# Second-norm, query and gate stages of the attention pipeline moved one batch earlier, with the hand-over into the mLSTM phase rearranged

A Trainium2 kernel in raw Bass, reviewed for correctness before it was run.

## The reference

~~~python
import numpy as np
import jax
import jax.numpy as jnp
def _softmax(x, axis=-1):
    return jax.nn.softmax(x, axis=axis)
def _gelu(x):
    return jax.nn.gelu(x, approximate=True)
def _silu(x):
    return jax.nn.silu(x)
def _sigmoid(x):
    return jax.nn.sigmoid(x)
def _layernorm(x, axis=-1, eps=1e-05):
    m = jnp.mean(x, axis=axis, keepdims=True)
    v = jnp.var(x, axis=axis, keepdims=True)
    return (x - m) / jnp.sqrt(v + eps)
def _scatter_add(tgt, idx, src, axis=0):
    return tgt.at[idx].add(src)
def _segment_sum(src, seg, n):
    return jax.ops.segment_sum(src, seg, n)
kernel_name = 'mk_decoder_preln_d1_seqx_r4_e81e9e'
def setup_inputs(seed: int=0):
    np.random.seed(seed)
    _w = jnp.asarray
    def _rec_inputs():
        import jax
        import jax.numpy as jnp
        _rk = jax.random.key(seed)
        x = -0.0002928 + 1 * jax.random.normal(jax.random.fold_in(_rk, 1), (16, 256, 256), jnp.float32)
        _lenS = 256 - jax.random.randint(jax.random.fold_in(_rk, 7), (16,), 0, max(1, 256 // 4) + 1, jnp.int32)
        _lenS2 = 256 - jax.random.randint(jax.random.fold_in(_rk, 8), (16,), 0, max(1, 256 // 4) + 1, jnp.int32)
        _ctx_1024P = jax.random.normal(jax.random.fold_in(_rk, 11), (16, 16, 256), jnp.float32)
        _ctx_1024c = jax.random.dirichlet(jax.random.fold_in(_rk, 511), 0.3 * jnp.ones((16,), jnp.float32), (16, 256))
        _ctx_1024t = jnp.einsum('bsk,bkd->bsd', _ctx_1024c, _ctx_1024P)
        _ctx_1024t = _ctx_1024t * jax.lax.rsqrt(jnp.mean(jnp.square(_ctx_1024t)) + 1e-12) * 0.953939
        ctx_1024 = -1.39393e-06 + 0.999914 * (_ctx_1024t + 0.3 * jax.random.normal(jax.random.fold_in(_rk, 611), (16, 256, 256), jnp.float32))
        return (x, ctx_1024)
    x, ctx_1024 = _rec_inputs()
    def _L0_attn_setup():
        import jax, jax.numpy as jnp
        import numpy as np
        key = jax.random.key(seed)
        k1, k2, k3 = jax.random.split(key, 3)
        B, S, D, N = (2, 512, 256, 16)
        H = D // N
        x = jax.random.normal(k1, (B, S, D), dtype=jnp.float32)
        W_qkv = jax.random.normal(k2, (N, D, 3 * H), dtype=jnp.float32) / np.sqrt(D).astype(np.float32)
        W_out = jax.random.normal(k3, (N, H, D), dtype=jnp.float32) / np.sqrt(D).astype(np.float32)
        return {'x': x, 'W_qkv': W_qkv, 'W_out': W_out}
    _L0_attn_all = _L0_attn_setup()
    _L0_attn_in = {k: v for k, v in _L0_attn_all.items() if k in ('W_qkv', 'W_out')}
    del _L0_attn_all
    def _L0_xattn_setup():
        import jax, jax.numpy as jnp
        import numpy as np
        B, S, DIM, NH = (2, 512, 256, 8)
        DH = DIM // NH
        GATE_SOFT_CAP = 15.0
        BACKEND_EPS = 5e-05
        NORM_EPS = 1e-06
        def _mlstm_parallel(q, k, v, i_pre, f_pre):
            log_fg = jax.nn.log_sigmoid(f_pre)
            lf_cs = jnp.cumsum(log_fg, axis=-1)
            lf = jnp.concatenate([jnp.zeros_like(lf_cs[..., :1]), lf_cs], axis=-1)
            log_d = lf[..., 1:, None] - lf[..., None, 1:] + i_pre[..., None, :]
            t_idx = jnp.arange(q.shape[2])
            mask = t_idx[:, None] >= t_idx[None, :]
            log_d = jnp.where(mask, log_d, -jnp.inf)
            m = jnp.max(log_d, axis=-1, keepdims=True)
            d_mat = jnp.exp(log_d - m)
            scores = jnp.einsum('bhtd,bhsd->bhts', q, k) * (1.0 / np.sqrt(DH))
            s_mat = scores * d_mat
            denom = jnp.maximum(jnp.abs(jnp.sum(s_mat, axis=-1, keepdims=True)), jnp.exp(-m)) + BACKEND_EPS
            return jnp.einsum('bhts,bhsd->bhtd', s_mat, v) / denom
        key = jax.random.key(seed)
        kq, kk, kv, kw = jax.random.split(key, 4)
        q = jax.random.normal(kq, (B, S, DIM), dtype=jnp.float32)
        k = jax.random.normal(kk, (B, S, DIM), dtype=jnp.float32)
        v = jax.random.normal(kv, (B, S, DIM), dtype=jnp.float32)
        ifgate_w = 0.02 * jax.random.normal(kw, (2 * NH, 3 * DIM), dtype=jnp.float32)
        ifgate_b = jnp.concatenate([jnp.full((NH,), -10.0, dtype=jnp.float32), jnp.linspace(3.0, 6.0, NH, dtype=jnp.float32)])
        outnorm_w = jnp.zeros((DIM,), dtype=jnp.float32)
        return {'q': q, 'k': k, 'v': v, 'ifgate_w': ifgate_w, 'ifgate_b': ifgate_b, 'outnorm_w': outnorm_w}
    _L0_xattn_all = _L0_xattn_setup()
    _L0_xattn_in = {k: v for k, v in _L0_xattn_all.items() if k in ('ifgate_w', 'ifgate_b', 'outnorm_w')}
    del _L0_xattn_all
    def _L0_ffn_setup():
        import jax, jax.numpy as jnp
        import numpy as np
        D_MODEL = 256
        N_EXPERTS = 8
        TOP_K = 2
        key = jax.random.key(seed)
        k1, k2, k3, k4 = jax.random.split(key, 4)
        B, S, D, E = (4, 512, D_MODEL, N_EXPERTS)
        dff = 4 * D
        lim = float(np.sqrt(6.0 / (D + dff)))
        return {'x': jax.random.normal(k1, (B, S, D), dtype=jnp.float32), 'router_w': jax.random.normal(k2, (D, E), dtype=jnp.float32) * (1.0 / np.sqrt(D)), 'router_b': jnp.zeros((E,), dtype=jnp.float32), 'expert_up': jax.random.uniform(k3, (E, dff, D), dtype=jnp.float32, minval=-lim, maxval=lim), 'expert_down': jax.random.uniform(k4, (E, D, dff), dtype=jnp.float32, minval=-lim, maxval=lim)}
    _L0_ffn_all = _L0_ffn_setup()
    _L0_ffn_in = {k: v for k, v in _L0_ffn_all.items() if k in ('router_w', 'router_b', 'expert_up', 'expert_down')}
    del _L0_ffn_all
    return {'x': x, 'ctx_1024': ctx_1024, 'L0_attn_W_qkv': _L0_attn_in['W_qkv'], 'L0_attn_W_out': _L0_attn_in['W_out'], 'L0_xattn_ifgate_w': _L0_xattn_in['ifgate_w'], 'L0_xattn_ifgate_b': _L0_xattn_in['ifgate_b'], 'L0_xattn_outnorm_w': _L0_xattn_in['outnorm_w'], 'L0_ffn_router_w': _L0_ffn_in['router_w'], 'L0_ffn_router_b': _L0_ffn_in['router_b'], 'L0_ffn_expert_up': _L0_ffn_in['expert_up'], 'L0_ffn_expert_down': _L0_ffn_in['expert_down']}
def reference(x, ctx_1024, L0_attn_W_qkv, L0_attn_W_out, L0_xattn_ifgate_w, L0_xattn_ifgate_b, L0_xattn_outnorm_w, L0_ffn_router_w, L0_ffn_router_b, L0_ffn_expert_up, L0_ffn_expert_down):
    import jax
    import jax.numpy as jnp
    def _L0_attn_ref(x, W_qkv, W_out):
        import jax, jax.numpy as jnp
        import numpy as np
        B, S, D = x.shape
        head_dim = W_qkv.shape[-1] // 3
        qkv = jnp.einsum('bsd,ndh->bnsh', x, W_qkv)
        q, k, v = jnp.split(qkv, 3, axis=-1)
        scale = jnp.asarray(1.0 / np.sqrt(head_dim), dtype=x.dtype)
        attn = jnp.einsum('bnqh,bnkh->bnqk', q, k) * scale
        mask = jnp.asarray(-10000000000.0, dtype=x.dtype) * (1.0 - jnp.tril(jnp.ones((S, S), dtype=x.dtype)))
        attn = jax.nn.softmax(attn + mask, axis=-1)
        out = jnp.einsum('bnqk,bnkh->bnqh', attn, v)
        out = out.reshape(B, -1, S)
        return jnp.einsum('bds,nhd->bsd', out, W_out)
    def _L0_xattn_ref(q, k, v, ifgate_w, ifgate_b, outnorm_w):
        import jax, jax.numpy as jnp
        import numpy as np
        B, S, DIM, NH = (2, 512, 256, 8)
        DH = DIM // NH
        GATE_SOFT_CAP = 15.0
        BACKEND_EPS = 5e-05
        NORM_EPS = 1e-06
        def _mlstm_parallel(q, k, v, i_pre, f_pre):
            log_fg = jax.nn.log_sigmoid(f_pre)
            lf_cs = jnp.cumsum(log_fg, axis=-1)
            lf = jnp.concatenate([jnp.zeros_like(lf_cs[..., :1]), lf_cs], axis=-1)
            log_d = lf[..., 1:, None] - lf[..., None, 1:] + i_pre[..., None, :]
            t_idx = jnp.arange(q.shape[2])
            mask = t_idx[:, None] >= t_idx[None, :]
            log_d = jnp.where(mask, log_d, -jnp.inf)
            m = jnp.max(log_d, axis=-1, keepdims=True)
            d_mat = jnp.exp(log_d - m)
            scores = jnp.einsum('bhtd,bhsd->bhts', q, k) * (1.0 / np.sqrt(DH))
            s_mat = scores * d_mat
            denom = jnp.maximum(jnp.abs(jnp.sum(s_mat, axis=-1, keepdims=True)), jnp.exp(-m)) + BACKEND_EPS
            return jnp.einsum('bhts,bhsd->bhtd', s_mat, v) / denom
        b, s, dim = q.shape
        gate_in = jnp.concatenate([q, k, v], axis=-1)
        pre = gate_in @ ifgate_w.T + ifgate_b
        pre = GATE_SOFT_CAP * jnp.tanh(pre / GATE_SOFT_CAP)
        i_pre = pre[..., :NH].transpose(0, 2, 1)
        f_pre = pre[..., NH:].transpose(0, 2, 1)
        qh = q.reshape(b, s, NH, DH).transpose(0, 2, 1, 3)
        kh = k.reshape(b, s, NH, DH).transpose(0, 2, 1, 3)
        vh = v.reshape(b, s, NH, DH).transpose(0, 2, 1, 3)
        h = _mlstm_parallel(qh, kh, vh, i_pre, f_pre)
        rrms = jax.lax.rsqrt(jnp.mean(h * h, axis=-1, keepdims=True) + NORM_EPS)
        gain = (1.0 + outnorm_w).reshape(1, NH, 1, DH)
        h = h * rrms * gain
        return h.transpose(0, 2, 1, 3).reshape(b, s, dim)
    def _L0_ffn_ref(x, router_w, router_b, expert_up, expert_down):
        import jax, jax.numpy as jnp
        import numpy as np
        D_MODEL = 256
        N_EXPERTS = 8
        TOP_K = 2
        B, S, D = x.shape
        E = expert_up.shape[0]
        x_flat = x.reshape(-1, D)
        logits = x_flat @ router_w + router_b
        probs = jax.nn.softmax(logits, axis=-1)
        top_w, top_idx = jax.lax.top_k(probs, TOP_K)
        comb = jnp.sum(top_w[..., None] * jax.nn.one_hot(top_idx, E, dtype=x.dtype), axis=1)
        output = jnp.zeros_like(x_flat)
        for e in range(E):
            h = jax.nn.gelu(x_flat @ expert_up[e].T, approximate=False)
            out_e = h @ expert_down[e].T
            output = output + comb[:, e:e + 1] * out_e
        return output.reshape(B, S, D)
    x = x + _L0_attn_ref(_layernorm(x, axis=-1), L0_attn_W_qkv, L0_attn_W_out)
    x = x + _L0_xattn_ref(_layernorm(x, axis=-1), ctx_1024, ctx_1024, L0_xattn_ifgate_w, L0_xattn_ifgate_b, L0_xattn_outnorm_w)
    x = x + _L0_ffn_ref(_layernorm(x, axis=-1), L0_ffn_router_w, L0_ffn_router_b, L0_ffn_expert_up, L0_ffn_expert_down)
    return x
_drawn_inputs = setup_inputs
def setup_inputs(seed=0):
    import zlib
    import numpy as np
    out = dict(_drawn_inputs(seed))
    spreads = {'L0_xattn_outnorm_w': (0.0, 0.1), 'L0_ffn_router_b': (0.0, 0.377)}
    factors = {}
    for name, (base, spread) in spreads.items():
        noise = np.random.default_rng([zlib.crc32(name.encode()), seed]).standard_normal(out[name].shape)
        drawn = base * np.exp(spread * noise) if base else spread * noise
        out[name] = jnp.asarray(drawn.astype(out[name].dtype))
    for name, factor in factors.items():
        out[name] = (out[name] * factor).astype(out[name].dtype)
    return out
~~~

## The kernel before

This version passed the check below.

Parts that the change does not touch are left out, as marked.

~~~python
import numpy as np
import concourse.bass as bass
from concourse import mybir
from contextlib import ExitStack
F32 = mybir.dt.float32
BF = mybir.dt.bfloat16
I32 = mybir.dt.int32
ALU = mybir.AluOpType
ACT = mybir.ActivationFunctionType
AX = mybir.AxisListType
B, S, D = 16, 256, 256
NT = B * 2
NH = 16
MH = 8
E = 8
TOK = B * S
NTILE = 71
REG = TOK + 128
XROWS = E * REG + (NTILE - TOK * 2 // 128) * 128
ROW = 260
NEG = -1.0e30
KF1 = 3
NQ = 3
LAG = 9
EARLY = 16
TBATCH = 9
ONES = float(np.array([0x3F803F80], np.uint32).view(np.float32)[0])
# ... lines 28 to 40 left out
        return 1
class Waits:
    def __init__(self, e):
        self.e, self.have = e, {}
    def wait_ge(self, sem, n):
        if n > self.have.get(id(sem), 0):
            self.have[id(sem)] = n
            self.e.wait_ge(sem, n)
def ok(b):
    return 0 <= b < B
ROUND = {
    "tensor": "AX:1 MG:1 S1:0:0 T0:1:0 PV:2 S1:0:1 QK:-1 T0:1:1 S0:0 VX:0 T2:1 GT:15 weights:1:2",
    "vector": "Gp:16 weights:-2:0 weights:-1:1 S1:0:1 X1:4 A6s:4 S0:0 RC:2 weights:1:2 MG:0 AX:0 S1:-1:0 Gs:15 A0s:-3",
    "scalar": "PV:2 A0n:-2 QK:-1 T0:1:1 Gt:13 A6c:4 weights:-2:0 A6n:4 VX:0 T2:1 weights:-1:1 AX:0 GT:15 MG:0 T0:0:0",
    "gpsimd": "weights:0:2 split:0 T0:1:0 A6s:4 T0:1:1 split:0 GT:15 T2:1 A6c:4 A0s:-3",
    "sync": "GT:15 BC:3 AX:1 OT:2 WB:2 XA:2 load:0:0 load:0:1 Go:16 queries:16 decays:16",
}
LIMITS = {"S1": (0, B - 1), "T0": (0, B - 1), "PV": (0, B - 2), "A0s": (0, B - 1), "A0n": (0, B - 1), "QK": (0, B - 1), "A6s": (0, B - 4),
          "A6n": (0, B - 4), "S0": (0, B - 1), "VX": (0, B - 1), "T2": (0, B - 1), "A6c": (0, B - 4), "X1": (0, B - 4), "OT": (0, B - 2), "XA": (0, B - 2),
          "RC": (0, B - 2), "WB": (0, B - 2), "BC": (0, B - 2), "AX": (-2, B), "MG": (0, B)}
def words(line):
    for word in line.split():
        kind, lag, *u = word.split(":")
        yield kind, int(lag), int(u[0]) if u else 0
def attn_steps(engine):
    parts = 0
    for i in range(-4, B + 3):
        for kind, lag, u in words(ROUND[engine]):
            b = i - lag
            if kind == "load":
                if ok(b):
                    yield kind, 2 * b + u, 0
            elif kind == "split":
                if ok(b):
                    yield kind, parts, 0
                    parts += 1
            elif kind not in LIMITS:
                if b == 0:
                    yield kind, u, 0
            elif LIMITS[kind][0] <= b <= LIMITS[kind][1]:
                yield kind, b, u
    yield "GE", 0, 0
    yield "PV", B - 1, 0
    yield "MG", B + 1, 0
    yield "OT", B - 1, 0
    yield "contexts", 0, 0
    yield "queries", 1, 0
    yield "WB", B - 1, 0
    yield "XA", B - 1, 0
    yield "decays", 1, 0
    yield "contexts", 1, 0
    yield "BC", B - 1, 0
def attention_rest():
    z = B - 1
    return {(0, 0): (("X1", z - 2), ("A6s", z - 2), ("RC", z), ("X1", z - 1), ("A6n", z - 2), ("A6c", z - 2)),
            (0, 1): (("A6s", z - 1), ("XQ", z - 2), ("A6n", z - 1), ("A6c", z - 1)), (0, 2): (("X1", z), ("A6s", z)),
            (1, 0): (("GA", z - 2), ("A6n", z)), (1, 1): (("XQ", z - 1), ("A6c", z)), (2, 0): (("XQ", z),), (2, 1): (("GA", z - 1),),
            (3, 0): (("GA", z), ("Gt", 1)), (3, 1): (("GT", 1),), (3, 2): (("Gs", 1),), (4, 2): (("GE", 1),), (5, 0): (("Gp", 1),),
            (5, 1): (("Go", 1),)}
def weight_chunks():
    loads, splits, pend, chunk = {}, {}, [], 32
    for i in range(B):
        new = range(chunk, chunk + (3 if i == B - 1 else 1 if i == 2 else 2))
        chunk = new.stop
        loads[i] = [c for c in new if c > 33]
        pend += new
        for u in range(3):
            if (u != 1 and (i, u) != (0, 0) or i == B - 1) and pend:
                splits.setdefault(i, []).append(pend.pop(0))
    return loads, splits
ORDER = {
    "tensor": "D:0:0 B6:4 R4:5 PV:1:1 S:0:0 rest:0:0 D:0:1 PV:1:2 rest:0:1 D:0:2 B5:3 S:0:1 PV:0:0 rest:0:2 B4:1 S:0:2",
    "vector": "B4x:2 rest:0:0 S:0:0 R5:5 R6:5 rest:0:1 B5s:2 S:0:1 rest:0:2 R2:4 B4:1 first:14 R3:4 S:0:2 R1:3",
    "scalar": "rest:0:2 split:0 B4p:2 D:0:0 B5n:3 split:0 rest:0:0 D:0:1 rest:0:1 split:0 R1:4 B3:1 B5:3 D:0:2",
    "gpsimd": "B4p:2 rest:0:0 sc:0 R6:5 split:0 split:0 sc:0 rest:0:1 sc:0 split:0 rest:0:2 B5s:2",
    "sync": "load:0 rest:0:2 B1:0:1 B1:-1:0 rest:0:0 B4o:2 rest:0:1 row:15",
}
def mlstm_steps(engine):
# ... lines 119 to 121 left out
    for i in range(B):
        for kind, lag, u in words(ORDER[engine]):
            b = i - lag
            if kind == "rest":
                for k, n in rest.get((i, u), ()):
                    yield k, n, 0
            elif kind == "load":
                for c in loads[i]:
                    yield kind, c, 0
            elif kind == "split":
                if splits[i]:
                    yield kind, splits[i].pop(0), 0
# ... lines 134 to 172 left out
def build(nc, x, ctx_in, ctx_t, wqkv, wout, wg, bg, gain, wr, br, wup, wdn, cst, out):
    xs = nc.dram_tensor("xs_scr", (XROWS, ROW), F32, kind="Internal").ap()
    osc = nc.dram_tensor("o_scr", (B, D * S), F32, kind="Internal").ap()
    rsc = nc.dram_tensor("r_scr", (B, 16 * D), F32, kind="Internal").ap()
    qsc = nc.dram_tensor("q_scr", (B, 128, 2048), BF, kind="Internal").ap()
    gsc = nc.dram_tensor("g_scr", (9, 128, 256), BF, kind="Internal").ap()
    st = ExitStack()
    with st:
        def sb(name, shape, dt, c=st):
            return c.enter_context(nc.sbuf_tensor(name, shape, dt))
        def sem(name):
            return st.enter_context(nc.semaphore(name))
        def sig(name, keys, step=1):
            return Signal(sem(name), keys, step)
        pairs = [st.enter_context(nc.psum_tensor(f"pair{i}", [128, 2, 512], F32)) for i in range(4)]
        banks = [pairs[i // 2][:, i % 2, :] for i in range(8)]
        XB = sb("XB", [128, NT, ROW], F32)
        WU = sb("WU", [128, E * 4096], BF)
        CF = sb("CF", [128, C_END], F32)
# ... lines 192 to 198 left out
        WR = sb("WR", [128, 2, 8], F32)
        BG = sb("BG", [128, 24], F32)
        EM = sb("EM", [128, 2, 128], F32)
        GN = sb("GN", [128, 2], F32)
        dsel = sb("dsel", [128, 2, 32], F32)
        stat = sb("stat", [128, 2, 2, 6], F32)
        LS = sb("LS", [128, 4, 2, 5], F32)
        STG = sb("STG", [128, 2, 512], F32)
# ... lines 207 to 221 left out
        K = sb("K", [128, NQ, 2, 2, 256], F32, ca)
        Q = sb("Q", [128, NQ, 2, 256], F32, ca)
        Mp = sb("Mp", [128, 2, 2, 4, 32], BF, ca)
        MT = sb("MT", [128, 2, 256], BF, ca)
# ... lines 226 to 233 left out
        XA = sb("XA", [128, 2, 2, 256], F32, ca)
        XR = sb("XR", [128, 2, 256], F32, ca)
        QN = sb("QN", [128, 2, 256], F32, ca)
        CnT = sb("CnT", [128, 2, 256], F32, ca)
        SPL = sb("SPL", [128, 2, 2048], BF, ca)
        Gq = sb("Gq", [128, 512], F32, ca)
        G = Gq[:, :].rearrange("p (k t c) -> p k t c", k=2, t=2)
# ... lines 241 to 244 left out
        MM = sb("MM", [64, 256], F32, ca)
# ... lines 246 to 249 left out
        PT = sb("PT", [128, 4, 2048], F32, ca)
        WQf = PT[:, 0, 0:1536].rearrange("p (k c) -> p k c", k=2)
        WO = OTs[:, 0:2, :]
# ... lines 253 to 256 left out
        LR = sb("LR", [128, 2, 3, 2, 256], BF, cl)
        CX = sb("CX", [128, 2, 2, 256], F32, cl)
        Q1 = sb("Q1", [128, 3072], BF, cl)
        cl.close()
        NX, NY, NF = 8, 3, NTILE - EARLY
# ... lines 262 to 266 left out
        TE = sb("TE", [128, NF], F32)
        TEi = sb("TEi", [128, NF], I32)
        RBi = sb("RBi", [128, NF], I32)
        RB = sb("RB", [128, NF], F32)
# ... lines 271 to 275 left out
        WD = sb("WD", [128, E * 4096], BF)
        WDO = [*range(5), *range(8, 32), *range(5, 8)]
        QS = (WD[:, 5120:8192], Q1[:, :])
        QB = [q[:, 0:2048].rearrange("p (a h k c) -> p a h k c", a=2, h=2, k=2) for q in QS]
        QC = [q[:, 2048:3072].rearrange("p (h k c) -> p h k c", h=2, k=2) for q in QS]
        cb = ExitStack()
        OB = sb("OB", [128, 512], F32)
# ... lines 283 to 288 left out
        SD = sb("SD", [128, 3, 4, 256], F32, cb)
        cb.close()
        XS = XB[:, 0:NX, :]
# ... lines 292 to 298 left out
        XPARTS = ((0, 2), (2, 4), (4, 16), (16, 32))
# ... lines 300 to 312 left out
        LNK = {k: i % 4 for i, k in enumerate(lns)}
# ... lines 314 to 326 left out
        mpT, mt_ = (sig(n, each) for n in ("mpT", "mt_"))
        t0m, ex0, pt0 = (sig(n, [(b, P, u) for b, P in of(pe_attn, "T0") for u in range(2)]) for n in ("t0m", "ex0", "pt0"))
        t2m, ex2, pt2 = (sig(n, [(b, u) for b, _ in of(pe_attn, "T2") for u in range(2)]) for n in ("t2m", "ex2", "pt2"))
        pv, ot_, rc_, x1_ = (sig(n, each) for n in ("pv", "ot_", "rc_", "x1_"))
        l_ot, l_dc, l_wb, l_bc, l_xa = sem("l_ot"), sem("l_dc"), sem("l_wb"), sem("l_bc"), [sem("l_xa0"), sem("l_xa1")]
        qn_, qT, qnh, qnl, ch_, cl_ = (sig(n, each) for n in ("qn_", "qT", "qnh", "qnl", "ch_", "cl_"))
        l_cx, l_sp = sem("l_cx"), [sem("l_sp0"), sem("l_sp1")]
        gate, ga_ = sig("gate", each), sig("ga_", each)
        users = []
        for kind, b, P in pe_attn:
            if kind in ("S1", "T0"):
                users += [(kind, b, P, u) for u in range(2)]
            elif kind in ("S0", "T2"):
                users += [(kind, b, u) for u in range(2)]
            elif kind in ("QK", "VX", "PV", "AX", "MG", "GT", "GE") or (kind, b) == ("weights", 2):
                users.append((kind, b))
        place = {u: i for i, u in enumerate(users)}
        def pair_of(*user):
            return pairs[place[user] % 4]
        def pair_free(w, *user):
# ... lines 347 to 350 left out
        def released(w, kind, b, *u):
            if kind == "S1":
                w.wait_ge(mx1.sem, mx1.at(b, *u))
            elif kind == "S0":
                w.wait_ge(mx0.sem, mx0.at(b, *u))
            elif kind == "T0":
                w.wait_ge(ex0.sem, ex0.at(b, *u))
            elif kind == "T2":
                w.wait_ge(ex2.sem, ex2.at(b, *u))
            elif kind == "QK":
                w.wait_ge(ko_.sem, ko_.at(b, 0))
            elif kind == "PV":
                w.wait_ge(ot_.sem, ot_.at(b))
            elif kind == "weights":
                w.wait_ge(wsq_, 1)
            elif kind == "VX":
                w.wait_ge(v_.sem, v_.at(b))
            elif kind == "AX":
                w.wait_ge(xl_.sem, xl_.at(b + 2))
                w.wait_ge(qnl.sem, qnl.at(b - 4))
            elif kind == "MG":
                w.wait_ge(mt_.sem, mt_.at(b))
                w.wait_ge(ga_.sem, ga_.at(b - 5))
            elif kind == "GT":
                w.wait_ge(g_act.sem, g_act.at("exp", b))
            elif kind == "GE":
                w.wait_ge(g_dve.sem, g_dve.at("em", b))
        def spl(b):
            return SPL[:, b % 2, :].rearrange("p (s h k c) -> p s h k c", s=2, h=2, k=2)
        def blk(n):
            return PT[:, n % 4, :]
        def high(t):
            return t.bitcast(BF).rearrange("p (c h) -> p c h", h=2)[:, :, 1]
        g_dve = sig("g_dve", [(k, q) for q in range(2) for k in ("cs", "gg", "MM", "run", "neg", *(("em", "pp") if q else ("pp", "em")))])
        g_act = sig("g_act", [(k, q) for q in range(2) for k in ("tanh", "exp", "ln", "em")])
# ... lines 386 to 390 left out
        UN = {u: i for i, u in enumerate(us)}
        d_, te_, s_, sd_ = (sig(n, us) for n in ("d_", "te_", "s_", "sd_"))
        pvb = sig("pvb", of(pe_steps, "PV"))
        ob_, obT, dn_, ms_, rl_, rg_, rs_, hh_, x2_ = (sig(n, each) for n in ("ob_", "obT", "dn_", "ms_", "rl_", "rg_", "rs_", "hh_", "x2_"))
        x3_, x3t, x3h, lg_ = (sig(n, each) for n in ("x3_", "x3t", "x3h", "lg_"))
# ... lines 396 to 418 left out
        ZS, ZD = pairs[0], pairs[1]
# ... lines 420 to 422 left out
        ISQ = float(1.0 / (32.0 ** 0.5))
        ISQ32 = float(1.0 / 32.0)
        EPS = 5e-5
        tb_users = [s[:2] for s in pe_steps if s[0] in ("XQ", "GA", "GT", "GE", "B4", "B5")]
        def tb_free(w, kind, b):
# ... lines 428 to 432 left out
            if kind == "XQ":
                w.wait_ge(qnl.sem, qnl.at(b))
            elif kind == "GA":
                w.wait_ge(ga_.sem, ga_.at(b))
            elif kind == "GT":
                w.wait_ge(g_act.sem, g_act.at("exp", b))
# ... lines 439 to 464 left out
        RV = CF[:, C_MASK + 64:C_MASK + 64 + 224].rearrange("p (k t c) -> p k t c", k=7, c=8)
        LG, PR, EQ, KY, O1, O2, TOT = (RV[:, k] for k in range(7))
        WV = WGf[:, :, :].rearrange("p a c -> p (a c)")
        MX, SM, KM, W2 = (WV[:, 32 + 4 * k:36 + 4 * k] for k in range(4))
        SS = WV[:, 48:56].rearrange("p (k t) -> p k t", k=2)
        CNT = WV[:, 56:64]
        MB = WV[:, 80:96].bitcast(BF)
        SLI = WV[:, 96:112].bitcast(I32).rearrange("p (r k t) -> p r k t", r=2, k=2)
# ... lines 473 to 475 left out
        def tensor_attn(e, w):
            for kind, b, P in pe_attn:
# ... lines 478 to 484 left out
                elif kind in ("S1", "S0"):
# ... lines 486 to 498 left out
                    for g in range(n):
                        a, par = (P, g) if kind == "S1" else (g // 2, g % 2)
                        q0 = 128 if kind == "S1" else 0
                        for j in range(4):
# ... lines 503 to 505 left out
                            if g == n - 1 and j % 2:
                                t.then_inc((s1m if kind == "S1" else s0m).sem, 1)
                elif kind in ("T0", "T2"):
                    r = b % NQ
# ... lines 510 to 517 left out
                    for g in range(n):
# ... lines 519 to 524 left out
                        for j in range(4):
# ... lines 526 to 528 left out
                            if g == n - 1 and j % 2:
                                t.then_inc((t0m if kind == "T0" else t2m).sem, 1)
                elif kind == "PV":
                    pair_free(w, "PV", b)
# ... lines 533 to 547 left out
                    t.then_inc(pv.sem, 1)
                elif kind == "QK":
                    pair_free(w, "QK", b)
                    ps = pair_of("QK", b)
                    w.wait_ge(xl_.sem, xl_.at(b))
                    w.wait_ge(wql, 1)
                    for x_ in range(2):
                        for a in range(2):
                            c = 256 * x_ + 128 * a
                            n = 0
                            for dk in range(2):
                                for wt, v in ((WQh, xTh), (WQh, xTl), (WQl, xTh)):
                                    t = e.matmul(ps[:, x_, 256 * a:256 * a + 256], wt[:, dk, c:c + 128], v[:, b % 2, dk, :], start=n == 0, stop=n == 5,
                                                 skip_group_check=True)
                                    n += 1
                    t.then_inc(qkm.sem, 1)
                elif kind == "VX":
                    pair_free(w, "VX", b)
                    ps = pair_of("VX", b)
                    w.wait_ge(wql, 2)
                    for tt in range(2):
                        n = 0
                        for dk in range(2):
                            for wt, v in ((WQh, xTh), (WQl, xTh), (WQh, xTl)):
                                t = e.matmul(ps[:, 0, 256 * tt:256 * tt + 256], v[:, b % 2, dk, 128 * tt:128 * tt + 128], wt[:, dk, 512:768],
                                             start=n == 0, stop=n == 5, skip_group_check=True)
                                n += 1
                    t.then_inc(vmm.sem, 1)
                elif kind == "AX":
                    pair_free(w, "AX", b)
                    ps = pair_of("AX", b)
                    for x_, m, src in ((1, b - 4, QN), (0, b + 2, xn)):
                        if not ok(m):
                            continue
                        if x_:
                            w.wait_ge(qn_.sem, qn_.at(m))
                        else:
                            w.wait_ge(xn_.sem, xn_.at(m))
                            w.wait_ge(l_c, 16)
                        for tt in range(2):
                            for dk in range(2):
                                t = e.transpose(ps[:, x_, 256 * dk + 128 * tt:256 * dk + 128 * tt + 128], src[:, tt, 128 * dk:128 * dk + 128], idf)
                        t.then_inc((qT if x_ else xT).sem, 1)
                elif kind == "MG":
                    pair_free(w, "MG", b)
                    ps = pair_of("MG", b)
                    if ok(b):
                        bb = ps[:, 0, :].bitcast(BF)
                        w.wait_ge(mx1.sem, mx1.at(b, 1, 1))
                        w.wait_ge(mx0.sem, mx0.at(b, 1))
                        for a in range(2):
                            for tt in range(2):
                                t = e.transpose(bb[:, 256 * a + 128 * tt:256 * a + 128 * tt + 128],
                                                Mp[:, tt, a, :, :].rearrange("p n c -> p (n c)"), idb[:, :])
                        t.then_inc(mpT.sem, 1)
                    if ok(b - 5):
                        tensor_gate_sums(e, w, b - 5, ps[:, 1, 0:32])
                elif kind == "GT":
                    pair_free(w, "GT", b)
                    tensor_gates(e, w, "GT", b, pair_of("GT", b)[:, 0, :])
                elif kind == "GE":
                    pair_free(w, "GE", b)
                    tensor_gates(e, w, "GE", b, pair_of("GE", b)[:, 0, :])
        def tensor_gates(e, w, kind, q, ps):
            if kind == "GT":
                w.wait_ge(g_act.sem, g_act.at("tanh", q))
                for k in range(2):
                    for tt in range(2):
                        t = e.transpose(ps[0:64, 256 * k + 128 * tt:256 * k + 128 * tt + 128], G[:, k, tt, gate_rows(q)], idf)
# ... lines 617 to 621 left out
        def tensor_gate_sums(e, w, m, ps):
            v = spl(m)
            w.wait_ge(cl_.sem, cl_.at(m))
            w.wait_ge(qnl.sem, qnl.at(m))
            w.wait_ge(wgs, 1)
            for tt in range(2):
# ... lines 628 to 813 left out
        def ln_stats(e, w, kind, b):
# ... lines 815 to 821 left out
            for tt in range(2):
                e.bn_stats(stat[:, k % 2, tt, 0:6], src[:, tt, :]).then_inc(dvc.sem, dvc.up())
            w.wait_ge(dvc.sem, dvc.n)
            for tt in range(2):
# ... lines 826 to 834 left out
        QKV = (slice(0, 512), slice(512, 768))
        def vector_weights(e, w, part):
# ... lines 837 to 851 left out
            w.wait_ge(dvc.sem, dvc.n)
            e.tensor_reduce(wsq[:, :], wtmp.rearrange("p (k c) -> p c k", c=32), AX.X, ALU.add).then_inc(wsq_, 1)
            w.wait_ge(wsq_, 1)
        def vector_denominators(e, w, b):
# ... lines 856 to 860 left out
        def vector_residual(e, w, b):
            r = b % 2
            w.wait_ge(l_xa[r], 16 * (b // 2 + 1))
            w.wait_ge(l_bc, 32 * (b + 1))
            e.tensor_tensor(XA[:, r, :, :], XA[:, r, :, :], XR[:, :, :], ALU.mult).then_inc(dvc.sem, dvc.up())
            w.wait_ge(dvc.sem, dvc.n)
            e.tensor_tensor(xb(b), XA[:, r, :, :], xb(b), ALU.add).then_inc(x1_.sem, 1)
        def vector_attn(e, w):
            for kind, b, P in dve_attn:
                if kind == "weights":
                    vector_weights(e, w, b)
                elif kind == "A0s":
                    w.wait_ge(x_lane(b), 16)
                    ln_stats(e, w, kind, b)
                elif kind == "A6s":
                    w.wait_ge(x1_.sem, x1_.at(b))
                    ln_stats(e, w, kind, b)
                elif kind == "S1":
                    w.wait_ge(mpT.sem, mpT.at(b - 1))
                    w.wait_ge(p_init.sem, p_init.at("Mp0"))
                    for u in range(2):
                        w.wait_ge(s1m.sem, s1m.at(b, P, u))
                        e.tensor_reduce(Mph[:, 1, P, 2 * u:2 * u + 2, :], pair_of("S1", b, P, u)[:, :, :].rearrange("p j (r c) -> p j r c", r=2),
                                        AX.X, ALU.max, negate=True).then_inc(mx1.sem, 1)
                elif kind == "S0":
                    for u in range(2):
                        w.wait_ge(s0m.sem, s0m.at(b, u))
                        e.tensor_reduce(Mph[:, 0, :, 2 * u:2 * u + 2, :].rearrange("p a j r -> p j a r"),
                                        pair_of("S0", b, u)[:, :, :].rearrange("p j (a r c) -> p j a r c", a=2, r=2),
                                        AX.X, ALU.max, negate=True).then_inc(mx0.sem, 1)
                elif kind == "RC":
                    vector_denominators(e, w, b)
                elif kind == "X1":
                    vector_residual(e, w, b)
                elif kind == "AX":
                    ps = pair_of("AX", b)
                    if ok(b - 4):
                        m = b - 4
                        w.wait_ge(qnh.sem, qnh.at(m))
                        e.tensor_tensor(spl(m)[:, 0, 1, :, :], ps[:, 1, :].rearrange("p (k c) -> p k c", k=2), spl(m)[:, 0, 0, :, :],
                                        ALU.subtract).then_inc(qnl.sem, 1)
                    if ok(b + 2):
                        m = b + 2
                        w.wait_ge(xh_.sem, xh_.at(m))
                        e.tensor_tensor(xTl[:, m % 2, :, :], ps[:, 0, :].rearrange("p (k c) -> p k c", k=2), xTh[:, m % 2, :, :],
                                        ALU.subtract).then_inc(xl_.sem, 1)
                elif kind == "MG" and ok(b - 5):
                    vector_gate_sums(e, w, b - 5, pair_of("MG", b)[:, 1, 0:32])
                elif kind == "Gs":
                    vector_gate_scans(e, w, b)
                elif kind == "GE":
                    vector_gate_ends(e, w, b, pair_of("GE", b)[:, 0, :])
                elif kind == "Gp":
                    vector_gate_parts(e, w, b)
        def vector_gate_sums(e, w, m, ps):
            w.wait_ge(gate.sem, gate.at(m))
            e.tensor_tensor(G[:, :, :, 8 * m:8 * m + 8], ps.rearrange("p (t k h) -> p k t h", t=2, k=2),
                            BG[:, 0:16].rearrange("p (k a h) -> p k a h", k=2, a=1).broadcast_to([128, 2, 2, 8]), ALU.add).then_inc(ga_.sem, 1)
        def vector_gate_scans(e, w, q):
            w.wait_ge(g_act.sem, g_act.at("ln", q))
# ... lines 921 to 934 left out
        def vector_gate_parts(e, w, q):
# ... lines 936 to 940 left out
            for n in range(3):
                for k, src in enumerate((gg_, MM)):
                    v = src[:, :] if n == 0 else rest[k]
                    t = e.tensor_copy(pp[:, 3 * k + n, :], v)
                    t.then_inc(g_dve.sem if n == 2 and k else dvc.sem, 1 if n == 2 and k else dvc.up())
                w.wait_ge(dvc.sem, dvc.n)
                for k, src in enumerate((gg_, MM)):
                    v = src[:, :] if n == 0 else rest[k]
                    if n < 2:
                        e.tensor_tensor(rest[k], v, pp[:, 3 * k + n, :], ALU.subtract).then_inc(dvc.sem, dvc.up())
                w.wait_ge(dvc.sem, dvc.n)
        def vector_mlstm(e, w, experts):
# ... lines 953 to 960 left out
            for kind, b, u in dve_steps:
# ... lines 962 to 975 left out
                elif kind == "XQ":
                    w.wait_ge(qnh.sem, qnh.at(b))
                    e.tensor_tensor(spl(b)[:, 0, 1, :, :], tb[:, :].rearrange("p (k c) -> p k c", k=2), spl(b)[:, 0, 0, :, :],
                                    ALU.subtract).then_inc(qnl.sem, 1)
                elif kind == "GA":
                    vector_gate_sums(e, w, b, tb[:, 0:32])
# ... lines 982 to 1100 left out
        def vector_moe(e, w):
# ... lines 1102 to 1128 left out
            return part
        def scaled(e, k, src, dst):
            for tt in range(2):
                t = e.activation(dst[:, tt, :], src[:, tt, :], ACT.Identity, bias=LS[:, k, tt, 4:5], scale=LS[:, k, tt, 3:4])
            return t
        def scalar_attn(e, w):
            for kind, b, P in act_attn:
                if kind == "weights" and b < 2:
                    w.wait_ge(l_w[b], 16)
                    e.activation(WQh[:, :, QKV[b]], WQf[:, :, QKV[b]], ACT.Copy).then_inc(wqh, 1)
                elif kind == "A0n":
                    w.wait_ge(rstd.sem, rstd.at("A0s", b))
                    w.wait_ge(xT.sem, xT.at(b - 1))
                    scaled(e, LNK["A0s", b], xb(b), xn).then_inc(xn_.sem, 1)
                elif kind == "A6n":
                    scalar_norm2(e, w, b)
                elif kind == "T0":
                    w.wait_ge(pv.sem, pv.at(b - 2 if P == 0 else b - 1))
                    w.wait_ge(wql, 2)
                    for u in range(2):
                        w.wait_ge(t0m.sem, t0m.at(b, P, u))
                        e.activation(blk(3 * b + P)[:, 1024 * u:1024 * u + 1024], pair_of("T0", b, P, u)[:, :, :].rearrange("p j c -> p (j c)"),
                                     ACT.Exp, scale=0.25).then_inc(ex0.sem, 1)
                elif kind == "T2":
                    w.wait_ge(pv.sem, pv.at(b - 1))
                    for u in range(2):
                        w.wait_ge(t2m.sem, t2m.at(b, u))
                        e.activation(blk(3 * b + 2)[:, 1024 * u:1024 * u + 1024], pair_of("T2", b, u)[:, :, :].rearrange("p j c -> p (j c)"),
                                     ACT.Exp, scale=0.25).then_inc(ex2.sem, 1)
                elif kind == "PV":
                    w.wait_ge(pv.sem, pv.at(b))
                    w.wait_ge(wsq_, 1)
                    w.wait_ge(l_ot, 64 * b)
                    w.wait_ge(l_dc, 16 * b)
                    e.activation(OTs[:, :, :].rearrange("p g c -> p (g c)").rearrange("p (s g d) -> p s g d", s=16, g=4),
                                 pair_of("PV", b)[:, :, :].rearrange("p a (r d s) -> p s (a r) d", r=2, s=16), ACT.Copy).then_inc(ot_.sem, 1)
                elif kind == "QK":
                    r = b % NQ
                    ps = pair_of("QK", b)
                    w.wait_ge(qkm.sem, qkm.at(b, 0))
                    w.wait_ge(t2m.sem, t2m.at(b - NQ, 1))
                    e.activation(Q[:, r, :, :], ps[:, 0, :].rearrange("p (a c) -> p a c", a=2), ACT.Copy).then_inc(q_.sem, 1)
                    e.activation(K[:, r, 0, :, :], ps[:, 1, :].rearrange("p (a c) -> p a c", a=2), ACT.Copy, scale=m0).then_inc(ke_.sem, 1)
                    e.activation(K[:, r, 1, :, :], ps[:, 1, :].rearrange("p (a c) -> p a c", a=2), ACT.Copy, scale=m1).then_inc(ko_.sem, 1)
                elif kind == "VX":
                    w.wait_ge(vmm.sem, vmm.at(b))
                    w.wait_ge(p_init.sem, p_init.at("V1"))
                    w.wait_ge(pv.sem, pv.at(b - 2))
                    e.activation(Vv[:, b % 2, :, :, 0:16], pair_of("VX", b)[:, 0, :].rearrange("p (t n h) -> p t n h", t=2, h=16),
                                 ACT.Copy).then_inc(v_.sem, 1)
                elif kind == "A6c":
                    scalar_context(e, w, b)
                elif kind == "AX":
                    ps = pair_of("AX", b)
                    if ok(b - 4):
                        scalar_queries(e, w, b - 4, ps[:, 1, :])
                    if ok(b + 2):
                        m = b + 2
                        w.wait_ge(xT.sem, xT.at(m))
                        w.wait_ge(vmm.sem, vmm.at(m - 2))
                        e.activation(xTh[:, m % 2, :, :], ps[:, 0, :].rearrange("p (k c) -> p k c", k=2), ACT.Copy).then_inc(xh_.sem, 1)
                elif kind == "MG" and ok(b):
                    w.wait_ge(mpT.sem, mpT.at(b))
                    w.wait_ge(t2m.sem, t2m.at(b - 1, 1))
                    e.activation(MT[:, :, :], pair_of("MG", b)[:, 0, 0:256].bitcast(BF).rearrange("p (a c) -> p a c", a=2), ACT.Copy).then_inc(mt_.sem, 1)
                elif kind in ("Gt", "GT", "GE"):
                    scalar_gates(e, w, kind, b, pair_of("GT", b)[:, 0, :])
        def scalar_gates(e, w, kind, q, ps):
            if kind == "Gt":
                w.wait_ge(ga_.sem, ga_.at(8 * q + 7))
                e.activation(G[:, :, :, gate_rows(q)], G[:, :, :, gate_rows(q)], ACT.Tanh, scale=1.0 / 15.0).then_inc(g_act.sem, 1)
            elif kind == "GT":
                w.wait_ge(g_pe.sem, g_pe.at("T", q))
                w.wait_ge(g_dve.sem, g_dve.at("pp", q - 1))
# ... lines 1203 to 1215 left out
        def scalar_norm2(e, w, b):
            w.wait_ge(rstd.sem, rstd.at("A6s", b))
            w.wait_ge(qT.sem, qT.at(b - 1))
            scaled(e, LNK["A6s", b], xb(b), QN).then_inc(qn_.sem, 1)
        def scalar_queries(e, w, m, ps):
            w.wait_ge(qT.sem, qT.at(m))
# ... lines 1222 to 1396 left out
        def gpsimd_moe(e, w):
            def weights(j):
                q = j % NX
                w.wait_ge(t_eb if j < EARLY else t_rb, 1)
# ... lines 1401 to 1422 left out
        def load_chunk(e, w, c):
            src, _, _, _ = chunk(c)
            if c >= 2:
                w.wait_ge(w_lo, c - 1)
            e.dma_start(STG[:, c % 2, :], src).then_inc(l_st[c % 2], 16)
        def contexts_t(e, w, b):
            w.wait_ge(ch_.sem, ch_.at(b - 1))
            w.wait_ge(cl_.sem, cl_.at(b - 1))
            e.dma_start(CnT[:, :, :], ctx_t[b]).then_inc(l_cx, 16)
        def queries_out(e, w, m):
            w.wait_ge(cl_.sem, cl_.at(m))
            w.wait_ge(qnl.sem, qnl.at(m))
            e.dma_start(qsc[m], SPL[:, m % 2, :]).then_inc(l_sp[m % 2], 16)
        def sync_attn(e, w):
# ... lines 1437 to 1460 left out
            for kind, b, P in sp_attn:
                if kind == "load":
                    load_chunk(e, w, b)
                elif kind == "OT":
                    w.wait_ge(ot_.sem, ot_.at(b))
                    w.wait_ge(rc_.sem, rc_.at(b - 1))
                    e.dma_start(dnc[:, :], OTs[16:128:32, :, :].rearrange("p g c -> p (g c)").rearrange("p (s c) -> p s c", c=32)).then_inc(l_dc, 16)
                    ov = osc[b, :].rearrange("(s h d) -> h s d", s=16, h=16)
                    for j in range(4):
                        e.dma_start(ov[:, :, 64 * j:64 * j + 64], OTs[32 * j:32 * j + 16, :, :].rearrange("p g c -> p (g c)").rearrange(
                            "p (s c) -> p s c", s=16)).then_inc(l_ot, 16)
                elif kind == "XA":
                    w.wait_ge(l_ot, 64 * (b + 1))
                    w.wait_ge(x1_.sem, x1_.at(b - 2))
                    e.dma_start(XA[:, b % 2, :, :], osc[b, :].rearrange("(t p d) -> p t d", t=2, p=128)).then_inc(l_xa[b % 2], 16)
                elif kind == "WB":
                    w.wait_ge(rc_.sem, rc_.at(b))
                    for j in range(4):
                        e.dma_start(rsc[b, :].rearrange("(s j k c) -> j s k c", s=16, j=4, k=2)[j], rc[32 * j:32 * j + 32, :]).then_inc(l_wb, 16)
                elif kind == "BC":
                    w.wait_ge(l_wb, 64 * (b + 1))
                    w.wait_ge(x1_.sem, x1_.at(b - 1))
                    for tt in range(2):
                        e.dma_start(XR[:, tt, :], rsc[b, 2048 * tt:2048 * tt + 2048].rearrange("(s a d) -> s a d", s=8, a=1).broadcast_to(
                            [8, 16, 256])).then_inc(l_bc, 16)
                elif kind == "AX":
                    if ok(b - 4):
                        queries_out(e, w, b - 4)
                    if ok(b - 3):
                        contexts_t(e, w, b - 3)
                elif kind == "Go":
                    gates_out(e, w, b)
                elif kind == "decays":
                    decays(e, w, b)
                    if b == 0:
                        load_chunk(e, w, 32)
                        load_chunk(e, w, 33)
                elif kind == "queries":
                    queries(e, w, b)
                elif kind == "contexts":
                    contexts(e, w, b)
        def gates_out(e, w, q):
# ... lines 1503 to 1505 left out
        def contexts(e, w, b):
            w.wait_ge(t2m.sem, t2m.at(B - 1, 1))
            w.wait_ge(pvb.sem, pvb.at(b - 2, 2))
            e.dma_start(CX[:, b % 2, :, :], ctx_in[b].rearrange("(t p) d -> p t d", p=128)).then_inc(l_cb[b % 2], 16)
        def queries(e, w, b):
            r = b % 2
            w.wait_ge(s_.sem, s_.at(b - 2, 2))
# ... lines 1513 to 1515 left out
            for j in range(4):
                e.dma_start(QB[r][32 * j:32 * j + 32, j % 2, :, :, :].rearrange("p h k c -> p (h k c)"),
                            qsc[b, 32 * j:32 * j + 32, 0:1024]).then_inc(l_q[r], 16)
        def decays(e, w, b):
            r = b % 2
            w.wait_ge(d_.sem, d_.at(b - 2, 2))
# ... lines 1522 to 1528 left out
        def sync_mlstm(e, w):
            for kind, b, u in sp_steps:
                if kind == "load":
                    load_chunk(e, w, b)
                elif kind == "B1":
# ... lines 1534 to 1618 left out
_INS = ["x", "ctx", "ctxt", "wqkv", "wout", "wg", "bg", "gain", "wr", "br", "wup", "wdn", "cst"]
# ... lines 1620 to 1660 left out
def kernel(**inputs):
# ... lines 1662 to 1666 left out
    args = [nc.dram_tensor(n + "_in", arrays[n].shape, F32, kind="ExternalInput").ap() for n in _INS]
    out = nc.dram_tensor("out_d", (TOK + 128, D), F32, kind="ExternalOutput").ap()
# ... lines 1669 to 1672 left out
~~~

## The change

The change shortens the software pipeline of the attention phase. The residual add, second layer norm, context split, query transpose and gate sums now run three to five batches behind the scores instead of four to six. More of this work finishes inside the attention rounds, so fewer leftover steps are threaded into the mLSTM rounds and the second half of the gates starts one round earlier. Weight-chunk loads also move ahead of the output stores on the sync queue.

~~~diff
--- before.py
+++ after.py
@@ -49,15 +49,15 @@
 def ok(b):
     return 0 <= b < B
 ROUND = {
     "tensor": "AX:1 MG:1 S1:0:0 T0:1:0 PV:2 S1:0:1 QK:-1 T0:1:1 S0:0 VX:0 T2:1 GT:15 weights:1:2",
-    "vector": "Gp:16 weights:-2:0 weights:-1:1 S1:0:1 X1:4 A6s:4 S0:0 RC:2 weights:1:2 MG:0 AX:0 S1:-1:0 Gs:15 A0s:-3",
-    "scalar": "PV:2 A0n:-2 QK:-1 T0:1:1 Gt:13 A6c:4 weights:-2:0 A6n:4 VX:0 T2:1 weights:-1:1 AX:0 GT:15 MG:0 T0:0:0",
-    "gpsimd": "weights:0:2 split:0 T0:1:0 A6s:4 T0:1:1 split:0 GT:15 T2:1 A6c:4 A0s:-3",
-    "sync": "GT:15 BC:3 AX:1 OT:2 WB:2 XA:2 load:0:0 load:0:1 Go:16 queries:16 decays:16",
+    "vector": "Gp:16 weights:-2:0 weights:-1:1 S1:0:1 X1:3 A6s:3 S0:0 RC:2 weights:1:2 MG:0 AX:0 S1:-1:0 Gs:15 A0s:-3",
+    "scalar": "PV:2 A0n:-2 QK:-1 T0:1:1 Gt:13 A6c:3 weights:-2:0 A6n:3 VX:0 T2:1 weights:-1:1 AX:0 GT:15 MG:0 T0:0:0",
+    "gpsimd": "weights:0:2 split:0 T0:1:0 A6s:3 T0:1:1 split:0 GT:15 T2:1 A6c:3 A0s:-3",
+    "sync": "GT:15 BC:3 load:0:0 load:0:1 AX:1 OT:2 WB:2 XA:2 Go:16 queries:16 decays:16",
 }
-LIMITS = {"S1": (0, B - 1), "T0": (0, B - 1), "PV": (0, B - 2), "A0s": (0, B - 1), "A0n": (0, B - 1), "QK": (0, B - 1), "A6s": (0, B - 4),
-          "A6n": (0, B - 4), "S0": (0, B - 1), "VX": (0, B - 1), "T2": (0, B - 1), "A6c": (0, B - 4), "X1": (0, B - 4), "OT": (0, B - 2), "XA": (0, B - 2),
+LIMITS = {"S1": (0, B - 1), "T0": (0, B - 1), "PV": (0, B - 2), "A0s": (0, B - 1), "A0n": (0, B - 1), "QK": (0, B - 1), "A6s": (0, B - 3),
+          "A6n": (0, B - 3), "S0": (0, B - 1), "VX": (0, B - 1), "T2": (0, B - 1), "A6c": (0, B - 3), "X1": (0, B - 3), "OT": (0, B - 2), "XA": (0, B - 2),
           "RC": (0, B - 2), "WB": (0, B - 2), "BC": (0, B - 2), "AX": (-2, B), "MG": (0, B)}
 def words(line):
     for word in line.split():
         kind, lag, *u = word.split(":")
@@ -91,13 +91,12 @@
     yield "contexts", 1, 0
     yield "BC", B - 1, 0
 def attention_rest():
     z = B - 1
-    return {(0, 0): (("X1", z - 2), ("A6s", z - 2), ("RC", z), ("X1", z - 1), ("A6n", z - 2), ("A6c", z - 2)),
-            (0, 1): (("A6s", z - 1), ("XQ", z - 2), ("A6n", z - 1), ("A6c", z - 1)), (0, 2): (("X1", z), ("A6s", z)),
-            (1, 0): (("GA", z - 2), ("A6n", z)), (1, 1): (("XQ", z - 1), ("A6c", z)), (2, 0): (("XQ", z),), (2, 1): (("GA", z - 1),),
-            (3, 0): (("GA", z), ("Gt", 1)), (3, 1): (("GT", 1),), (3, 2): (("Gs", 1),), (4, 2): (("GE", 1),), (5, 0): (("Gp", 1),),
-            (5, 1): (("Go", 1),)}
+    return {(0, 0): (("RC", z), ("X1", z - 1), ("A6s", z - 1), ("A6n", z - 1), ("A6c", z - 1)), (0, 1): (("GA", z - 2), ("XQ", z - 1)),
+            (0, 2): (("X1", z), ("A6s", z)), (1, 0): (("A6n", z), ("A6c", z), ("GA", z - 1)), (1, 1): (("XQ", z),),
+            (2, 0): (("GA", z), ("Gt", 1)), (2, 1): (("GT", 1),), (2, 2): (("Gs", 1),), (3, 2): (("GE", 1),), (4, 0): (("Gp", 1),),
+            (4, 1): (("Go", 1),)}
 def weight_chunks():
     loads, splits, pend, chunk = {}, {}, [], 32
     for i in range(B):
         new = range(chunk, chunk + (3 if i == B - 1 else 1 if i == 2 else 2))
@@ -366,12 +365,12 @@
             elif kind == "VX":
                 w.wait_ge(v_.sem, v_.at(b))
             elif kind == "AX":
                 w.wait_ge(xl_.sem, xl_.at(b + 2))
-                w.wait_ge(qnl.sem, qnl.at(b - 4))
+                w.wait_ge(qnl.sem, qnl.at(b - 3))
             elif kind == "MG":
                 w.wait_ge(mt_.sem, mt_.at(b))
-                w.wait_ge(ga_.sem, ga_.at(b - 5))
+                w.wait_ge(ga_.sem, ga_.at(b - 4))
             elif kind == "GT":
                 w.wait_ge(g_act.sem, g_act.at("exp", b))
             elif kind == "GE":
                 w.wait_ge(g_dve.sem, g_dve.at("em", b))
@@ -575,9 +574,9 @@
                     t.then_inc(vmm.sem, 1)
                 elif kind == "AX":
                     pair_free(w, "AX", b)
                     ps = pair_of("AX", b)
-                    for x_, m, src in ((1, b - 4, QN), (0, b + 2, xn)):
+                    for x_, m, src in ((1, b - 3, QN), (0, b + 2, xn)):
                         if not ok(m):
                             continue
                         if x_:
                             w.wait_ge(qn_.sem, qn_.at(m))
@@ -599,10 +598,10 @@
                             for tt in range(2):
                                 t = e.transpose(bb[:, 256 * a + 128 * tt:256 * a + 128 * tt + 128],
                                                 Mp[:, tt, a, :, :].rearrange("p n c -> p (n c)"), idb[:, :])
                         t.then_inc(mpT.sem, 1)
-                    if ok(b - 5):
-                        tensor_gate_sums(e, w, b - 5, ps[:, 1, 0:32])
+                    if ok(b - 4):
+                        tensor_gate_sums(e, w, b - 4, ps[:, 1, 0:32])
                 elif kind == "GT":
                     pair_free(w, "GT", b)
                     tensor_gates(e, w, "GT", b, pair_of("GT", b)[:, 0, :])
                 elif kind == "GE":
@@ -893,20 +892,20 @@
                 elif kind == "X1":
                     vector_residual(e, w, b)
                 elif kind == "AX":
                     ps = pair_of("AX", b)
-                    if ok(b - 4):
-                        m = b - 4
+                    if ok(b - 3):
+                        m = b - 3
                         w.wait_ge(qnh.sem, qnh.at(m))
                         e.tensor_tensor(spl(m)[:, 0, 1, :, :], ps[:, 1, :].rearrange("p (k c) -> p k c", k=2), spl(m)[:, 0, 0, :, :],
                                         ALU.subtract).then_inc(qnl.sem, 1)
                     if ok(b + 2):
                         m = b + 2
                         w.wait_ge(xh_.sem, xh_.at(m))
                         e.tensor_tensor(xTl[:, m % 2, :, :], ps[:, 0, :].rearrange("p (k c) -> p k c", k=2), xTh[:, m % 2, :, :],
                                         ALU.subtract).then_inc(xl_.sem, 1)
-                elif kind == "MG" and ok(b - 5):
-                    vector_gate_sums(e, w, b - 5, pair_of("MG", b)[:, 1, 0:32])
+                elif kind == "MG" and ok(b - 4):
+                    vector_gate_sums(e, w, b - 4, pair_of("MG", b)[:, 1, 0:32])
                 elif kind == "Gs":
                     vector_gate_scans(e, w, b)
                 elif kind == "GE":
                     vector_gate_ends(e, w, b, pair_of("GE", b)[:, 0, :])
@@ -1179,10 +1178,10 @@
                 elif kind == "A6c":
                     scalar_context(e, w, b)
                 elif kind == "AX":
                     ps = pair_of("AX", b)
-                    if ok(b - 4):
-                        scalar_queries(e, w, b - 4, ps[:, 1, :])
+                    if ok(b - 3):
+                        scalar_queries(e, w, b - 3, ps[:, 1, :])
                     if ok(b + 2):
                         m = b + 2
                         w.wait_ge(xT.sem, xT.at(m))
                         w.wait_ge(vmm.sem, vmm.at(m - 2))
@@ -1483,12 +1482,12 @@
                     for tt in range(2):
                         e.dma_start(XR[:, tt, :], rsc[b, 2048 * tt:2048 * tt + 2048].rearrange("(s a d) -> s a d", s=8, a=1).broadcast_to(
                             [8, 16, 256])).then_inc(l_bc, 16)
                 elif kind == "AX":
-                    if ok(b - 4):
-                        queries_out(e, w, b - 4)
                     if ok(b - 3):
-                        contexts_t(e, w, b - 3)
+                        queries_out(e, w, b - 3)
+                    if ok(b - 2):
+                        contexts_t(e, w, b - 2)
                 elif kind == "Go":
                     gates_out(e, w, b)
                 elif kind == "decays":
                     decays(e, w, b)
~~~

## The check

The check is the build for the chip, then a run in the instruction-level simulator with its race detector on. The run must end, and the outputs must be finite and agree with the reference within bounds. The ways it can end:

A. it passes
B. a data race: two accesses to the same memory (SBUF, PSUM or DRAM) that nothing orders, a PSUM bank conflict among them
C. a semaphore race: a wait that different increments can meet, or an increment or clear that is not ordered with a wait and can change what the wait sees
D. deadlock or hang: instructions wait on each other for ever, whether the build finds the cycle, the simulator stops, or the run times out
E. NaN or inf turns up in an output or on the way
F. wrong values: finite, but they differ from the reference by more than the check allows
G. a read of memory that was never written or still holds another tile's data, or an access out of bounds
H. the build refuses the kernel: no space, an operand or instruction that the hardware rules do not allow, or a check of the builder such as low-precision accumulation
I. the chip stops the program with an error

## The review, before the run

**Steady-state rounds.** Vector runs `X1:3` in round i. It needs `l_bc` from BC(i-3), which now sits in sync's same round. BC(i-3) waits for WB(i-3), RC(i-3) and OT(i-3), all in round i-1, and for `x1_.at(b - 1)`, which is X1(i-4) in vector round i-1. There is no cycle.

- XA has two slots and `x1_.at(b - 2)` guards reuse. XR has one slot, guarded by `x1_.at(b - 1)`. Both are safe.
- QN: A6n(i-3) waits for `qT.at(b - 1)`, from tensor AX(i-1) at the head of round i. A6n and the AX transpose moved together, so this is safe.
- CnT: contexts_t(i-3) is issued in sync round i and waits for `ch_` and `cl_` of i-4, from round i-1. Safe.
- SPL: context, query and gate stages all shift by one, so their distances are unchanged within the rounds.
- Moved loads: `load(2i+1)` needs the second gpsimd split of round i-1. On gpsimd that split stands behind A6s(i-4), which needs X1(i-4). Safe.
- PSUM pairs: the user order in `ROUND["tensor"]` is unchanged. `released` follows the new offsets (`qnl.at(b - 3)`, `ga_.at(b - 4)`).

**Hand-over, counted with B = 16, z = 15.** Each batch must occur exactly once.

- X1, A6s, A6n and A6c: the limits reach B-3 = 13, and the rest adds 14 and 15. Exact.
- Queries: AX runs to b = 16, so m = b-3 reaches 13, and the rest adds XQ 14 and 15. Exact.
- Transposed contexts: AX now reaches 14. The leftover issue of 15 is in code not shown.
- Gate sums: `"MG": (0, B)` covers m = b-4 up to 12. However, `attn_steps` still ends with `yield "MG", B + 1, 0`, and `ok(17 - 4)` is true, so batch 13 is summed there. The new `attention_rest` also has `(0, 1): (("GA", z - 2), ...)`, which is batch 13 again. Before, MG(17) gave 12 and the rest gave 13 to 15, which was exact. Now there are 17 gate sums for 16 keys.

**What the duplicate does.** MG(17) raises `gate` to 14, and vector answers by raising `ga_` to 14. In the rest, tensor GA(13) writes `tb[:, 0:32]`. Vector GA(13) guards its read with `w.wait_ge(gate.sem, gate.at(m))`, which is 14 and already met. No visible wait orders that read of `tb` after the second set of matmuls. Vector reaches it after S(0,0), while tensor reaches GA(13) only after D(0,1) and PV steps.

The release side fails as well. XQ(14) is the next user of `tb`. The visible GA release there is `ga_.at(13)` = 14, also already met, so its transposes can overwrite the bank while vector reads it. The PSUM page of the Trainium skill states that a TensorE write and a VectorE read on one bank and quadrant must be separated by a semaphore.

Both counts then stay one ahead:

- `gate.at(14)` = 15 can be met by the duplicate of 13.
- Scalar `Gt` waits for `ga_.at(15)` = 16, which is met after GA(14). The tanh over G can therefore overlap vector's write of batch 15.
- `gate.at(13)` no longer protects SPL slot 1 from a writer of batch 15 while the second GA(13) reads it.

**Other outcomes.** No wait asks for more increments than arrive, so a hang is unlikely. All `gate` increments come from tensor and all `ga_` increments from vector, so no wait has competing sources. The `tb` bank was probably written during attention, so a read of unwritten data is unlikely. Wrong gate values would follow, but the race detector should stop the run first.

Least trusted place: `("GA", z - 2)` in `attention_rest` beside `yield "MG", B + 1, 0`.

Chances: A 6%, B 80%, C 3%, D 4%, E 1%, F 3%, G 1%, H 1%, I 1%.

Forecast: B

## The result

The version failed with a data race.

~~~text
PsumBankConflict: PSUM bank conflict (core 0): DVE READ(pair3) and the earlier PE WRITE(pair3) both use PSUM bank 6, partitions 0-31, and nothing orders them: the earlier instruction is PE instruction #3392 and engine DVE is only synchronized with PE instructions through #3362. Two engines may not access one 2048-byte PSUM bank within the same 32-partition quadrant at the same time, reads included and whether or not their bytes overlap (here partitions 0-127 on PE and 0-127 on DVE): the bank is one single-ported RAM per partition and the hardware does not arbitrate. On trn2 the NEFF runs to completion and NRT reports TRAINIUM_NC_ERROR_TYPE_PSUM_COLLISION (NRT_EXEC_COMPLETED_WITH_ERR, code 1004), a colliding read can return corrupted data and a colliding Activation or DVE write is mostly dropped; measured for every pairing of a PE write, an Activation read or write and a DVE read or write in one block, clean across quadrants and across banks. Order the two with a semaphore wait, or put them on different banks. (neuron-cc's scheduler fences such pairs, in a pass concourse does not run; Tile serializes the accesses to each PSUM bank.)
Prior Instruction I-12263 :  PE Matmult out=[dt.float32@pair3_set+16:[[1024, 128], [1, 16]]] in=[dt.bfloat16@WGs_set+80:[[128, 128], [1, 16]], dt.bfloat16@SPL_set+3968:[[4096, 128], [1, 128]]] start_tensor_calc=False stop_tensor_calc=True tile_size=(128, 128) tile_position=(0, 0)  update:S[gate]++1
Current Instruction I-6519 : DVE TensorTensor out=[dt.float32@Gq_set+104:[[512, 128], [128, 4], [1, 8]]] in=[dt.float32@pair3_set:[[1024, 128], [8, 2], [16, 2], [1, 8]], dt.float32@BG_set:[[24, 128], [8, 2], [0, 2], [1, 8]]] op=AluOpType.add  update:S[ga_]++1
~~~

## The repair

A later version passed the same check. Against the failing version:

~~~diff
--- before.py
+++ after.py
@@ -75,19 +75,18 @@
                     yield kind, parts, 0
                     parts += 1
             elif kind not in LIMITS:
                 if b == 0:
                     yield kind, u, 0
             elif LIMITS[kind][0] <= b <= LIMITS[kind][1]:
                 yield kind, b, u
     yield "GE", 0, 0
     yield "PV", B - 1, 0
-    yield "MG", B + 1, 0
     yield "OT", B - 1, 0
     yield "contexts", 0, 0
     yield "queries", 1, 0
     yield "WB", B - 1, 0
     yield "XA", B - 1, 0
     yield "decays", 1, 0
     yield "contexts", 1, 0
     yield "BC", B - 1, 0
 def attention_rest():
~~~

## Why

**The fault.** Batch 13 gets its gate sum twice, from two lists that both claim it.

The lag in the MG step went from five to four: `if ok(b - 4):` on tensor and `elif kind == "MG" and ok(b - 4):` on vector. With B = 16, `"MG": (0, B)` lets b run from 0 to 16, so the rounds now sum batches up to 16 - 4 = 12. The tail of `attn_steps` still has `yield "MG", B + 1, 0`. It gives 17 - 4 = 13. The new `attention_rest` also has `("GA", z - 2)` at (0, 1), and z = 15 makes that 13 as well.

Before the change the same tail line gave 17 - 5 = 12, and the rest began with GA(13). That made sixteen sums for sixteen batches. Afterwards there are seventeen.

**From the duplicate to the message.** Tensor's MG(17) raises `gate` to its fourteenth increment. Vector's MG(17) step waits for that and raises `ga_` to fourteen.

Later, in the mLSTM rounds, tensor's GA(13) writes the shared bank `tb`. Vector's GA(13) reads it under `w.wait_ge(gate.sem, gate.at(m))`. That value is 14 and was reached by MG(17), so the wait says nothing about the second set of matmuls. If the same `Waits` object serves both phases, the second wait is not even emitted.

The printed operands fit:

- The vector output starts at `Gq_set+104`, and 104 = 8 × 13. This is batch 13.
- Its input is `pair3_set` at offset 0. MG reads `ps[:, 1, 0:32]`, which would start at offset 512, so this is the GA form.
- The matmul writes `pair3_set+16`, again the first half of the pair, and carries `update:S[gate]++1`.
- Its SPL operand starts at 3968, past 2048, so it uses slot 1 and an odd batch. Batch 15 is excluded: tensor's gate sum waits for `qnl.at(m)`, and vector's XQ(15) stands after GA(13) in vector's order. It is therefore the second sum of batch 13.

The tool found vector synchronised with PE only through #3362, while the write ends at #3392. That is what a wait satisfied by the earlier sum leaves behind.

**The repair.** It deletes one line, `yield "MG", B + 1, 0`. The rounds then supply batches 0 to 12 and the rest supplies 13, 14 and 15. The fourteenth `gate` increment can come only from GA(13), so vector's wait orders the read after the write. The later waits on `gate` and `ga_` return to the right count.

Nothing else is lost. For b = 17 the transpose half of MG is skipped by `if ok(b):`, and scalar's MG also needs `ok(b)`. This cures the cause and does not merely quiet the checker. The repair has no unrelated lines.

Dropping `("GA", z - 2)` instead would also leave sixteen sums. That was not run.

**Not settled.** Which step #3362 belongs to is not shown. The run stopped at the first conflict, so the later consequences of the extra count (batches 14 and 15, and the tanh over G) were not observed. The values that run would have produced are unknown.

## On a chip

It would be a real hazard on a chip. The Trainium skill's PSUM page says a TensorE write and a VectorE access overlapping on one bank and quadrant are not arbitrated, raise an error status and can corrupt the read. From the code, a read that came before the matmuls would instead put whatever `tb` held into the gates of batch 13. How often either would happen depends on timing, which nothing here shows.

## The review in hindsight

The review was right in letter, place and mechanism. The deciding step was counting each kind across the round limits, the tail and the rest: "Now there are 17 gate sums for 16 keys." It then carried the count into the wait: `gate.at(13)` is 14 "and already met". The tool reported exactly that pair of accesses: vector's gate sum for batch 13 against the matmuls into `tb`.

Two details were loose. The review put tensor's GA(13) "after D(0,1) and PV steps", but in round 0 the entries `PV:1:1` and `PV:1:2` give b = -1, which is no real batch, so probably only D and S steps stand before it. The same sentence suggests that vector would arrive first, while the tool names the PE write as the earlier access. Neither matters to the verdict, because the conflict rests on the missing order in either direction.

## What to carry to other kernels

When a pipeline lag changes, list for every stage which batch each source emits (round limits, tail steps and leftover tables) and check that every batch occurs exactly once. A tail written as a fixed index such as `B + 1` changes its meaning when the offset inside the step changes. A duplicated producer on a counting semaphore need not hang: it can leave a later wait already satisfied, so the fault can appear as an unordered access to a shared bank.
